# Shortening the layer-0 software pipeline by one step: new lags, list/count/split/deal reordered across engines, layer-norm staging shifted, and the prefix-sum PSUM slot moved

A Trainium2 kernel in raw Bass, reviewed for correctness before it was run.

## The reference

~~~python
import numpy as np
import jax
import jax.numpy as jnp
def _softmax(x, axis=-1):
    return jax.nn.softmax(x, axis=axis)
def _gelu(x):
    return jax.nn.gelu(x, approximate=True)
def _silu(x):
    return jax.nn.silu(x)
def _sigmoid(x):
    return jax.nn.sigmoid(x)
def _layernorm(x, axis=-1, eps=1e-05):
    m = jnp.mean(x, axis=axis, keepdims=True)
    v = jnp.var(x, axis=axis, keepdims=True)
    return (x - m) / jnp.sqrt(v + eps)
def _scatter_add(tgt, idx, src, axis=0):
    return tgt.at[idx].add(src)
def _segment_sum(src, seg, n):
    return jax.ops.segment_sum(src, seg, n)
kernel_name = 'mk_adj_preln_d2_adj_r2_6a01e2'
def setup_inputs(seed: int=0):
    np.random.seed(seed)
    _w = jnp.asarray
    def _rec_inputs():
        import jax
        import jax.numpy as jnp
        _gk = jax.random.key(seed)
        x = -0.0005207 + 1.001 * jax.random.normal(jax.random.fold_in(_gk, 1), (8192, 128), jnp.float32)
        _a = jax.random.bernoulli(jax.random.fold_in(_gk, 2), 0.000488281, (8192, 8192))
        _a = jnp.logical_or(_a, jnp.swapaxes(_a, -1, -2))
        _a = jnp.logical_or(_a, jnp.eye(8192, dtype=bool))
        adj = _a.astype(jnp.int32)
        return (x, adj)
    x, adj = _rec_inputs()
    def _L0_gnn_setup():
        import jax, jax.numpy as jnp
        import numpy as np
        ALPHA = 0.2
        NEG_INF = -9000000000000000.0
        key = jax.random.key(seed)
        k1, k2, k3, k4 = jax.random.split(key, 4)
        N, F_in, F_out = (4096, 128, 128)
        x = jax.random.normal(k1, (N, F_in), dtype=jnp.float32)
        adj = jax.random.randint(k2, (N, N), 0, 2, dtype=jnp.int32)
        W = jax.random.normal(k3, (F_in, F_out), dtype=jnp.float32) * (1.0 / np.sqrt(F_in))
        a = jax.random.normal(k4, (2 * F_out, 1), dtype=jnp.float32) * 0.05
        return {'x': x, 'adj': adj, 'W': W, 'a': a}
    _L0_gnn_all = _L0_gnn_setup()
    _L0_gnn_in = {k: v for k, v in _L0_gnn_all.items() if k in ('W', 'a')}
    del _L0_gnn_all
    def _L1_gnn_setup():
        import math
        import jax, jax.numpy as jnp
        import numpy as np
        N = 4096
        F_IN = 128
        F_OUT = 128
        key = jax.random.key(seed)
        ks = jax.random.split(key, 9)
        s = 1.0 / math.sqrt(F_IN)
        return {'x': jax.random.normal(ks[0], (N, F_IN), dtype=jnp.float32), 'adj': jax.random.randint(ks[1], (N, N), 0, 2, dtype=jnp.int32), 'Wq': jax.random.uniform(ks[2], (F_OUT, F_IN), jnp.float32, -s, s), 'bq': jax.random.uniform(ks[3], (F_OUT,), jnp.float32, -s, s), 'Wk': jax.random.uniform(ks[4], (F_OUT, F_IN), jnp.float32, -s, s), 'bk': jax.random.uniform(ks[5], (F_OUT,), jnp.float32, -s, s), 'Wv': jax.random.uniform(ks[6], (F_OUT, F_IN), jnp.float32, -s, s), 'bv': jax.random.uniform(ks[7], (F_OUT,), jnp.float32, -s, s)}
    _L1_gnn_all = _L1_gnn_setup()
    _L1_gnn_in = {k: v for k, v in _L1_gnn_all.items() if k in ('Wq', 'bq', 'Wk', 'bk', 'Wv', 'bv')}
    del _L1_gnn_all
    return {'x': x, 'adj': adj, 'L0_gnn_W': _L0_gnn_in['W'], 'L0_gnn_a': _L0_gnn_in['a'], 'L1_gnn_Wq': _L1_gnn_in['Wq'], 'L1_gnn_bq': _L1_gnn_in['bq'], 'L1_gnn_Wk': _L1_gnn_in['Wk'], 'L1_gnn_bk': _L1_gnn_in['bk'], 'L1_gnn_Wv': _L1_gnn_in['Wv'], 'L1_gnn_bv': _L1_gnn_in['bv']}
def reference(x, adj, L0_gnn_W, L0_gnn_a, L1_gnn_Wq, L1_gnn_bq, L1_gnn_Wk, L1_gnn_bk, L1_gnn_Wv, L1_gnn_bv):
    import jax
    import jax.numpy as jnp
    def _L0_gnn_ref(x, adj, W, a):
        import jax, jax.numpy as jnp
        import numpy as np
        ALPHA = 0.2
        NEG_INF = -9000000000000000.0
        h = x @ W
        F_out = h.shape[1]
        a1 = a[:F_out, 0]
        a2 = a[F_out:, 0]
        s1 = h @ a1
        s2 = h @ a2
        e = jax.nn.leaky_relu(s1[:, None] + s2[None, :], negative_slope=ALPHA)
        scores = jnp.where(adj > 0, e, NEG_INF)
        attention = jax.nn.softmax(scores, axis=1)
        h_prime = attention @ h
        return jax.nn.elu(h_prime)
    def _L1_gnn_ref(x, adj, Wq, bq, Wk, bk, Wv, bv):
        import math
        import jax, jax.numpy as jnp
        import numpy as np
        N = 4096
        F_IN = 128
        F_OUT = 128
        q = x @ Wq.T + bq
        k = x @ Wk.T + bk
        v = x @ Wv.T + bv
        d = q.shape[-1]
        scores = q @ k.T / jnp.sqrt(jnp.asarray(d, q.dtype))
        neg = jnp.asarray(-9000000000000000.0, scores.dtype)
        scores = jnp.where(adj > 0, scores, neg)
        attention = jax.nn.softmax(scores, axis=-1)
        att = attention @ v
        return jax.nn.elu(att)
    h = jnp.maximum(_layernorm(x, axis=-1), 0.0)
    x = x + _L0_gnn_ref(h, adj, L0_gnn_W, L0_gnn_a)
    h = jnp.maximum(_layernorm(x, axis=-1), 0.0)
    x = x + _L1_gnn_ref(h, adj, L1_gnn_Wq, L1_gnn_bq, L1_gnn_Wk, L1_gnn_bk, L1_gnn_Wv, L1_gnn_bv)
    return x
_drawn_inputs = setup_inputs
def setup_inputs(seed=0):
    import zlib
    import numpy as np
    out = dict(_drawn_inputs(seed))
    spreads = {}
    factors = {'L1_gnn_Wq': 4.857, 'L1_gnn_bq': 8.0, 'L1_gnn_Wk': 4.468, 'L1_gnn_bk': 8.0}
    for name, (base, spread) in spreads.items():
        noise = np.random.default_rng([zlib.crc32(name.encode()), seed]).standard_normal(out[name].shape)
        drawn = base * np.exp(spread * noise) if base else spread * noise
        out[name] = jnp.asarray(drawn.astype(out[name].dtype))
    for name, factor in factors.items():
        out[name] = (out[name] * factor).astype(out[name].dtype)
    return out
~~~

## The kernel before

This version passed the check below.

Parts that the change does not touch are left out, as marked.

~~~python
from contextlib import ExitStack
import concourse.bass as bass
from concourse import mybir
P = 128
F32 = mybir.dt.float32
F16 = mybir.dt.float16
BF16 = mybir.dt.bfloat16
I32 = mybir.dt.int32
U32 = mybir.dt.uint32
U16 = mybir.dt.uint16
ALU = mybir.AluOpType
ACT = mybir.ActivationFunctionType
AX = mybir.AxisListType
NEG = -9000000000000000.0
ALPHA = 0.2
EPS = 1e-05
SEGS = 16
PLACE = 64
PARTS = 8
WORDS = 8 * PARTS
DEPTH = 3
ROUND = 1.5 * 2 ** 29
SLOTS = 24
REGULAR = 6
OVER = SLOTS - REGULAR
OWN = 1 + REGULAR
CHUNKS = 3
ROWS = OWN + CHUNKS
QCOLS = CHUNKS * 128
GROUP = 4
QUARTERS = 4
WIDTH = 132
LISTED = 129
DEALT = 155
def two_layer_graph_attention(nc, x, adj, W, a, Wq, bq, Wk, bk, Wv, bv, out):
    N, D = x.shape
    assert D == P and N == SEGS * 512
    T = N // P
    G = T // GROUP
    SCALE = float(D) ** -0.5
    DE = D + 1
    QUARTER = N // QUARTERS
    x_tiles = x.rearrange("(t p) d -> p t d", p=P)
    out_tiles = out.rearrange("(t p) d -> p t d", p=P)
    col = lambda v: v.rearrange("(p o) -> p o", o=1)
    table0 = nc.dram_tensor("table0", [N + 1, WIDTH], F32, kind="Internal").ap()
    table1 = nc.dram_tensor("table1", [N + 1, D], F32, kind="Internal").ap()
    with ExitStack() as ctx:
        ARENA = 53000
        arena = ctx.enter_context(nc.sbuf_tensor("arena", [P, ARENA], F32))
        psum = ctx.enter_context(nc.psum_tensor("psum", [P, 8, 512], F32))
        sem = lambda name: ctx.enter_context(nc.semaphore(name))
        top = [0]
        def place(shape, dt=F32):
            count = 1
            for n in shape:
                count *= n
            words = -(-count * (2 if dt in (BF16, F16, U16) else 4) // 4)
            words += words % 2
            v = arena[:, top[0]:top[0] + words]
# ... lines 61 to 70 left out
        X = place([T, D])
# ... lines 72 to 109 left out
        S = place([2, 1 + SLOTS])
# ... lines 111 to 198 left out
        wpmax = place([QUARTERS])
        wnmax = place([1])
        wrsum = place([1])
        wrrec = place([1])
        wAT = place([P])
        wz = place([D])
        wzneg = place([D])
        wzexp = place([D])
        wzpos = place([D])
        bank = lambda n: psum[:, n, :]
        V = [bank(0), bank(1)]
        deal_ps = [bank(2 + k)[:, 0:CHUNKS * DEALT].rearrange("p (c k) -> p c k", c=CHUNKS) for k in range(2)]
        acc_ps = [bank(4), bank(5)]
        by_slot_ps = [bank(6)[:, 32 * k:32 * k + OVER] for k in range(2)]
        max_ps = [bank(6)[:, 64 + 8 * k:64 + 8 * k + CHUNKS] for k in range(2)]
        ends_ps = bank(7)[:, 0:2]
        bad_ps = bank(7)[0:1, 104:105]
        own_ps = [bank(k)[:, 0:CHUNKS * P].rearrange("p (c q) -> p c q", c=CHUNKS) for k in range(2)]
        uq_ps = [bank(2 + k)[:, 0:CHUNKS * DE].rearrange("p (c d) -> p c d", c=CHUNKS) for k in range(2)]
        h_col_ps = bank(7)[:, 0:P]
        u_ps = bank(7)[:, 128:128 + DE]
        accT_ps = [bank(4 + k)[:, 256:256 + P] for k in range(2)]
        o_ps = [bank(4 + k)[:, 384:384 + D] for k in range(2)]
        consts_in = sem("consts_in")
        x_in = [sem(f"x_in{k}") for k in range(4)]
        diag_in = sem("diag_in")
        pool_consts = sem("pool_consts")
        dve_consts = sem("dve_consts")
        spread_done = sem("spread_done")
        w_turned = sem("w_turned")
        w_turned_sb = sem("w_turned_sb")
# ... lines 230 to 335 left out
        w_at_done = sem("w_at_done")
        w_o_done = sem("w_o_done")
        w_z_done = sem("w_z_done")
        w_zneg_done = sem("w_zneg_done")
        w_zpos_done = sem("w_zpos_done")
        w_zexp_done = sem("w_zexp_done")
        w_y_done = sem("w_y_done")
        w_x_done = sem("w_x_done")
        WCH = 512
        WCHUNKS = N // WCH
        PER_QUARTER = max(QUARTER // WCH, 1)
        WTILES = WCH // P
        wpsS = [bank(0), bank(1)]
        wpsT = [bank(2), bank(3)]
        block = ctx.enter_context(nc.Block())
        PICK, LATE, DONE = 3, 6, 7
        PAIRS = T // 2
        UNITS = T // 2
        def live(t, lag):
            return not isinstance(t, int) or 0 <= t - lag < T
        def at_least(eng, what, n):
            if not isinstance(n, int) or n > 0:
                eng.wait_ge(what, n)
        def unrolled(body, end):
            for g in range(end):
                body(g)
        def bodies(eng, body, lo, hi, end):
            for g in range(lo):
                body(g)
            with eng.Fori(lo, hi) as g:
                body(g)
            for g in range(hi, end):
                body(g)
        def counted(eng, n, body):
            body(0, True)
            with eng.Fori(1, n) as i:
                body(i, False)
        def groups(eng, body):
            body(0, True, G == 1)
            with eng.Fori(1, G - 1) as g:
                body(g, False, False)
            body(G - 1, False, True)
        one = lambda v: v.rearrange("p (o k) -> p o k", o=1)
        @block.sync
        def _(sp):
            for k in range(4):
                sp.dma_start(X[:, 16 * k:16 * k + 16, :], x_tiles[:, 16 * k:16 * k + 16, :]).then_inc(x_in[k], 16)
            def load_adj(tile, k, q):
                sp.dma_start(adj_sb[:, k, q, :], adj[bass.ds(tile * P, P), q * QUARTER:(q + 1) * QUARTER])\
                  .then_inc(adj_in[k][q], 16)
            for n, w in enumerate((W, Wq, Wk, Wv)):
# ... lines 387 to 393 left out
            def load_self(v, k):
                sp.dma_start(Gt[:, k, 0, :], table0[bass.ds(v * P + 1, P), :]).then_inc(self_in[k], 16)
            def load_group(g):
                for b in range(GROUP):
                    s = g * GROUP + b
                    if live(s, -2):
                        for q in range(QUARTERS):
                            sp.wait_ge(mask_done, QUARTERS * s + q + 1)
                            load_adj(s + 2, b % 2, q)
                    if isinstance(s, int) and s == 5:
                        sp.wait_ge(zeros_in, 32)
                        for k in range(4):
                            sp.wait_ge(table0_in[k], 16 * UNITS // 4)
                        load_self(0, 0)
                    if not isinstance(s, int) or 5 <= s < T + 4:
                        at_least(sp, summed, s - 7)
                        load_self(s - 4, b)
                    if b == 2 and (not isinstance(g, int) or 0 <= g - 3 < G):
                        sp.wait_ge(stage_done, (g - 2) * GROUP)
                        sp.dma_start(table1[1:N + 1, :].rearrange("(t p) d -> p t d", p=P)
                                     [:, bass.ds((g - 3) * GROUP, GROUP), :], stage[:, :, :]).then_inc(table1_in, 16)
            bodies(sp, load_group, 4, 15, 19)
            sp.wait_ge(flag_done, 1)
            whole = sp.value_load(flag[0:1, 0:1], min_val=0, max_val=1)
            with sp.If(whole > 0):
                sp.wait_ge(x_done, T)
                sp.wait_ge(stage_done, T)
                sp.wait_ge(table1_in, 16 * G)
                sp.dma_start(X[:, :, :], x_tiles).then_inc(w_x_again, 16)
                for layer in range(2):
                    def load_whole(t, first):
                        for q in range(QUARTERS):
                            if layer or not first:
                                sp.wait_ge(w_adj_used[q], t + layer * T)
                            elif q == 0:
                                sp.wait_ge(w_x_again, 16)
                            sp.dma_start(wadj[:, q, :], adj[bass.ds(t * P, P), q * QUARTER:(q + 1) * QUARTER])\
                              .then_inc(w_adj_in[q], 16)
                    counted(sp, T, load_whole)
# ... lines 433 to 435 left out
            with sp.Else():
                sp.wait_ge(table1_in, 16 * G)
                def write_out(g):
                    sp.wait_ge(x_done, T + (g + 1) * GROUP)
                    sp.dma_start(out_tiles[:, bass.ds(g * GROUP, GROUP), :], X[:, bass.ds(g * GROUP, GROUP), :])\
                      .then_inc(out_written, 16)
                def own_rows(g):
                    for b in range(GROUP):
                        t = g * GROUP + b
                        sp.wait_ge(summed, T + t - 3)
                        sp.dma_start(Gt[:, b, 0, 0:D], table1[bass.ds(t * P + 1, P), :]).then_inc(self_in[b], 16)
                    if not isinstance(g, int) or g >= 2:
                        write_out(g - 2)
# ... lines 449 to 453 left out
        def _(pool):
# ... lines 455 to 473 left out
            nc.gpsimd.iota(iota_q[:, :], pattern=[[P, CHUNKS]], base=0, channel_multiplier=1,
                           allow_small_or_imprecise_dtypes=True).then_inc(pool_consts, 1)
            pool.wait_ge(pool_consts, 15)
            pool.dma_start(table0[0:1, :], zeros).then_inc(zeros_in, 16)
# ... lines 478 to 485 left out
            for v in range(T):
                if v >= GROUP:
                    pool.wait_ge(summed, v - 3)
                pool.wait_ge(idx_done, v + 1)
                for c in range(ROWS - 1):
# ... lines 491 to 495 left out
            with pool.If(whole > 0):
                for layer in range(2):
                    with pool.Fori(0, WCHUNKS) as i:
                        pool.wait_ge(w_h_done, (i + 1) * WTILES + layer * T)
                        nc.gpsimd.tensor_copy(wH[:, bass.ds(i * WTILES, WTILES), :], wstage[:, :, :]).then_inc(w_h_kept, 1)
                    pool.wait_ge(w_ht_done, (layer + 1) * WCHUNKS)
                    def copy_rows(i, first):
                        if layer or not first:
                            pool.wait_ge(w_u_done, i + layer * T)
                        nc.gpsimd.tensor_copy(wrows[:, :], wHT[:, bass.ds(i * P, P)]).then_inc(w_rows_done, 1)
                    counted(pool, T, copy_rows)
            with pool.Else():
                pool.wait_ge(summed, T)
                nc.gpsimd.memset(Gt[:, :, :, D:DE], 1.0).then_inc(ones_in_rows, 1)
                pool.wait_ge(ones_in_rows, 1)
                pool.wait_ge(table1_in, 16 * G)
                for t in range(T):
                    pool.wait_ge(summed, T + t - 3)
                    for c in range(ROWS - 1):
                        pool.indirect_dma_start(Gt[:, t % GROUP, c + 1, 0:D], None, table1,
# ... lines 516 to 518 left out
        def _(dve):
# ... lines 520 to 525 left out
            nc.vector.tensor_copy(ident16[:, :], ident[:, :]).then_inc(dve_consts, 1)
            nc.vector.tensor_copy(upto[:, :], hT[:, 0, 0:P]).then_inc(dve_consts, 1)
            nc.vector.tensor_scalar(iota_odd[:, :], mine[:, 0, :], 2.0, 1.0, ALU.mult, ALU.add).then_inc(dve_consts, 1)
            nc.vector.tensor_scalar(place16[:, :], h_rows.rearrange("p a b d -> p (a b d)"), -(PLACE - 1) / 2, None, ALU.add)\
# ... lines 530 to 537 left out
            DVE_CONSTS = 9 + SEGS
# ... lines 539 to 597 left out
            def extract(t, b, n):
# ... lines 599 to 601 left out
                if n == PARTS - 1:
                    ins.then_inc(top_done, 1)
            DECODE = 11
            def decode(pair, k, tile):
                step = [0]
                def done(ins):
                    ins.then_inc(decoded, 1)
                    step[0] += 1
                def after(n):
                    dve.wait_ge(decoded, DECODE * pair + n)
                flat = words[:, k, :, :].rearrange("p n w -> p (n w)")
                high = lambda v: v.bitcast(U16).rearrange("p (n w h) -> p n w h", n=2, h=2)[:, :, :, 1]
                dve.wait_ge(top_done, tile + 2)
                done(nc.vector.tensor_scalar(moved[:, :], flat, ROUND, None, ALU.add))
                after(1)
# ... lines 617 to 643 left out
                assert step[0] == DECODE, step
            def list_tile(tile, pair):
                k, to = tile % 2, dealt[:, tile % GROUP, LISTED:LISTED + SLOTS]
                dve.wait_ge(decoded, DECODE * (pair + 1))
                nc.vector.max(cand[:, k, WORDS:WORDS + 8], second[:, :, k, :]).then_inc(second_done, 1)
                dve.wait_ge(second_done, tile + 1)
                now = cand[:, k, :]
                for n in range(SLOTS // 8):
                    nc.vector.max(to[:, 8 * n:8 * n + 8], now).then_inc(list_top, 1)
                    if n + 1 < SLOTS // 8:
# ... lines 654 to 656 left out
                        now = cand2[:, n, :]
            def count(tile, r, pair):
                at = bass.ds(tile, 2)
                dve.wait_ge(list_top, SLOTS // 8 * (tile + 2))
                nc.vector.tensor_scalar(is_listed[:, :, :], dealt[:, r:r + 2, LISTED:LISTED + SLOTS], 0.0, None, ALU.is_gt)\
                  .then_inc(count_done, 1)
                dve.wait_ge(count_done, 4 * pair + 1)
                nc.vector.tensor_reduce(count_all[:, at], is_listed[:, :, :], AX.X, ALU.add).then_inc(count_done, 1)
                dve.wait_ge(count_done, 4 * pair + 2)
                nc.vector.tensor_scalar(over16[:, :], count_all[:, at], -float(REGULAR), 0.0, ALU.add, ALU.max)\
                  .then_inc(count_done, 1)
                nc.vector.tensor_scalar(len_all[:, at], count_all[:, at], -float(REGULAR), 0.0, ALU.add, ALU.max)\
                  .then_inc(count_done, 1)
                nc.vector.tensor_copy(dealt[:, r:r + 2, P:DEALT:DEALT - 1 - P], self_s1[:, at, :]).then_inc(count_kept, 1)
            def split(tile, r, pair):
                at = bass.ds(tile, 2)
                dve.wait_ge(ends_done, pair + 1)
                nc.vector.tensor_tensor(dealt[:, r:r + 2, LISTED + SLOTS], ends_ps, over16[:, :], ALU.subtract).then_inc(split_done, 1)
                nc.vector.scalar_tensor_tensor(out=mid_all[:, at], in0=ends_ps, scalar=-2.0, in1=over16[:, :],
                                               op0=ALU.mult, op1=ALU.add).then_inc(split_done, 1)
                nc.vector.tensor_scalar(end_all[:, at], ends_ps, 1.0, None, ALU.mult).then_inc(split_done, 1)
            def mark(v, b):
                dve.wait_ge(dist_done, v + 1)
                nc.vector.tensor_scalar(mine[:, b, :], dist[:, b % 2, :], len_all[:, v:v + 1], None, ALU.is_lt)\
                  .then_inc(mine_done, 1)
            PICK_STEPS = 5
# ... lines 683 to 721 left out
            def maxima(tt, k):
# ... lines 723 to 725 left out
                dve.wait_ge(s_done, 2 * tt + 2)
                nc.vector.tensor_reduce(neg_max[:, k, :], S[:, k, :], AX.X, ALU.max, negate=True).then_inc(max_done, 1)
            def below(tt, k):
                dve.wait_ge(max_spread, tt + 1)
# ... lines 730 to 743 left out
            def total(tt, k, width):
                dve.wait_ge(acc_done, tt + 1)
                dve.wait_ge(chained, OWN * (tt + 1))
                nc.vector.tensor_tensor(acc_sb[:, k, 0:width], acc_ps[k][:, 0:width], acc_sb[:, k, 0:width], ALU.add)\
                  .then_inc(summed, 1)
                dve.wait_ge(summed, tt + 1)
                nc.vector.reciprocal(rinv[:, k, :], acc_sb[:, k, width - 1:width]).then_inc(rinv_done, 1)
            def finish(w, tt, k):
# ... lines 752 to 759 left out
            def measure(w, b):
                dve.wait_ge(x_done, w + 1)
                nc.vector.bn_stats(stats[:, b, :], X[:, bass.ds(w, 1), :]).then_inc(stats_done, 1)
            def moments(g):
                def after(n):
# ... lines 765 to 775 left out
            def polish(g):
# ... lines 777 to 780 left out
                after(6)
                nc.vector.scalar_tensor_tensor(out=m_sq[:, :], in0=m_var[:, :], scalar=EPS, in1=m_sq[:, :],
                                               op0=ALU.add, op1=ALU.mult).then_inc(moment1, 1)
                after(7)
                nc.vector.tensor_scalar(m_sq[:, :], m_sq[:, :], -0.5, 1.5, ALU.mult, ALU.add).then_inc(moment1, 1)
                after(8)
                at_least(dve, stage_done, g * GROUP)
                nc.vector.tensor_tensor(m_rstd[:, :], m_root[:, :], m_sq[:, :], ALU.mult).then_inc(moment1, 1)
                after(9)
                nc.vector.scalar_tensor_tensor(out=m_shift[:, :], in0=m_sum[:, :], scalar=-0.5, in1=m_rstd[:, :],
                                               op0=ALU.mult, op1=ALU.mult).then_inc(shift_done, 1)
            def survey(g):
                for b in range(GROUP):
                    t = g * GROUP + b
                    u, v, w = t - LATE, t - PICK, t - DONE
                    if b % 2 and live(t, 3):
                        split(t - 3, (t - 3) % GROUP, (t - 3) // 2)
                    if live(t, -1):
                        at_least(dve, packed, t)
                        hide_diag(t + 1, (b + 1) % 2)
                    if live(t, LATE):
                        score0(u, u % 2, u % GROUP, u // GROUP + 1)
                    if live(t, DONE):
                        weigh(w, w % 2, w % GROUP)
                    if live(t, PICK):
                        mark(v, v % GROUP)
                    for n in range(PARTS):
                        if n < OWN and live(t, DONE):
                            add_slot(w, w % 2, w % GROUP, n, D + 3)
                        if live(t, 0):
                            extract(t, b, n)
                    if live(t, LATE):
                        maxima(u, u % 2)
                    if live(t, DONE):
                        total(w, w % 2, D + 3)
                    if t < 3:
                        for i in range(12 * t, min(12 * t + 12, UNITS)):
                            keep_turned(i)
                            if i:
                                keep_rows(i - 1)
                        if t == 2:
                            keep_rows(UNITS - 1)
                    if live(t, PICK):
                        pick(v, v % GROUP)
                    if live(t, 1):
                        pair = (t - 1) // 2
                        if b % 2:
                            decode(pair, pair % 2, t - 1)
                        list_tile(t - 1, pair)
                        if b % 2 == 0:
                            count(t - 2, (t - 2) % GROUP, pair)
                    if live(t, DONE):
                        finish(w, w, w % 2)
                        measure(w, w % GROUP)
                    if live(t, LATE):
                        below(u, u % 2)
                    if b == 3 and 0 <= g - 2 < G:
                        polish(g - 2)
                    if b == 2 and 0 <= g - 2 < G:
                        moments(g - 2)
                    if t == T + 3:
                        judge()
                    if t == T + 5:
                        dve.wait_ge(bad_summed, 1)
                        nc.vector.tensor_scalar(flag[0:1, :], bad_ps, 0.5, None, ALU.is_gt).then_inc(flag_done, 1)
            def judge():
                dve.wait_ge(mask_done, QUARTERS * T)
                dve.wait_ge(split_done, 3 * PAIRS)
                nc.vector.tensor_reduce(sums[:, :], sum_all[:, :, :], AX.X, ALU.add).then_inc(bad_done, 1)
                nc.vector.tensor_tensor(counts[:, :], count_all[:, :], self_s1[:, :, 0], ALU.add).then_inc(bad_done, 1)
                nc.vector.tensor_scalar(is_over[:, :], end_all[:, :], float(QCOLS), None, ALU.is_gt).then_inc(bad_done, 1)
                dve.wait_ge(bad_done, 2)
                nc.vector.tensor_tensor(sums[:, :], sums[:, :], counts[:, :], ALU.not_equal).then_inc(bad_done, 1)
                nc.vector.tensor_scalar(is_bare[:, :], counts[:, :], 1.0, None, ALU.is_lt).then_inc(bad_done, 1)
                dve.wait_ge(bad_done, 5)
                nc.vector.tensor_reduce(bad[:, 0:1], sums[:, :], AX.X, ALU.max).then_inc(bad_done, 1)
# ... lines 857 to 863 left out
            with dve.If(whole > 0):
                def moments(nth):
                    with dve.Fori(0, T) as i:
                        dve.sem_inc(in_step, 1)
                        nc.vector.bn_stats(stats_w[:, bass.ds(i, 1), :], X[:, bass.ds(i, 1), :]).then_inc(w_stats_done, 1)
                    dve.wait_ge(w_stats_done, nth * T)
                    nc.vector.tensor_tensor(gap_w[:, :], stats_w[:, :, 1], stats_w[:, :, 4], ALU.subtract).then_inc(w_gap_done, 1)
# ... lines 871 to 885 left out
                for layer in range(2):
# ... lines 887 to 892 left out
                    with dve.Fori(0, WCHUNKS) as i:
                        dve.wait_ge(w_h_turned, i + 1 + layer * WCHUNKS)
                        nc.vector.tensor_copy(wHT[:, bass.ds(i * WCH, WCH)], wpsT[0]).then_inc(w_ht_done, 1)
                    with dve.Fori(0, T) as i:
                        t = i + base
                        dve.wait_ge(w_u_done, t + 1)
                        nc.vector.tensor_scalar(wcbias[:, :], bank(7)[:, 0:1], mix_bias[:, layer, D:DE],
                                                1.0 if layer == 0 else SCALE, ALU.add, ALU.mult).then_inc(w_cbias_done, 1)
                        for q in range(QUARTERS):
                            piece = wS[:, q * QUARTER:(q + 1) * QUARTER]
# ... lines 903 to 995 left out
        def _(act):
            flat = adj.rearrange("n m -> (n m)")
            act.dma_start(diag[:, :], flat[0:N * N:N + 1].rearrange("(t p) -> p t", p=P),
                          allow_slow_non_contiguous=True).then_inc(diag_in, 16)
            act.preload_act_table_set("natural_log_exp_and_others")
            act.wait_ge(pool_consts, 15)
# ... lines 1002 to 1022 left out
            def post(tt, k, src):
                act.wait_ge(rinv_done, tt + 1)
                nc.scalar.activation(pos[:, k, :], src, ACT.Relu, scale=rinv[:, k, :])
                nc.scalar.activation(zexp[:, k, :], src, ACT.Exp, scale=rinv[:, k, :]).then_inc(post_done, 1)
            def prob_rows(tt, k):
                act.wait_ge(max_done, tt + 1)
                nc.scalar.activation(p10[:, k, 0:OWN], S[:, k, 0:OWN], ACT.Exp, bias=neg_max[:, k, :]).then_inc(p_done, 1)
            def prob_over(tt, k):
                act.wait_ge(gap_done, tt + 1)
                nc.scalar.activation(p10[:, k, OWN:ROWS], gap[:, k, :], ACT.Exp).then_inc(p_done, 1)
            def survey(g):
                for b in range(GROUP):
                    t = g * GROUP + b
                    u, v, w = t - LATE, t - PICK, t - DONE
                    def quarter(q):
                        m = t + 2 if q == 0 else t + 1
                        if m < T:
                            if q == 0:
                                act.wait_ge(packed, m - 1)
                            read_quarter(m, m % 2, q, m // 2 + 1)
                    if live(t, DONE):
                        prob_over(w, w % 2)
                    if live(t, PICK):
                        act.wait_ge(split_done, 3 * (v // 2 + 1))
                        at_least(act, mine_done, v - 1)
                        measure_spans(v)
                    quarter(1)
                    quarter(2)
                    if live(t, PICK):
                        act.wait_ge(deal_done, v + 1)
                        nc.scalar.activation(owned_list[:, v % GROUP, :, :], deal_ps[v % 2], ACT.Identity).then_inc(owned_done, 1)
                    if live(t, LATE):
                        prob_rows(u, u % 2)
                    if live(t, DONE):
                        post(w, w % 2, acc_sb[:, w % 2, 0:D])
                    quarter(3)
                    if t < 3:
                        for i in range(12 * t, min(12 * t + 12, UNITS)):
                            start_rows(i)
                    if b == 3 and 0 <= g - 2 < G:
                        act.wait_ge(moment1, 9 * (g - 2) + 5)
                        nc.scalar.activation(m_root[:, :], m_var[:, :], ACT.Ln, bias=eps[:, 0:1]).then_inc(root_done, 1)
                        act.wait_ge(root_done, 2 * (g - 2) + 1)
                        nc.scalar.activation(m_root[:, :], m_root[:, :], ACT.Exp, scale=-0.5).then_inc(root_done, 1)
                    if b < 2 and 0 <= g - 3 < G:
                        if b == 0:
                            act.wait_ge(shift_done, g - 2)
                            at_least(act, table1_in, 16 * (g - 3))
                        for n in (2 * b, 2 * b + 1):
                            nc.scalar.activation(stage[:, n:n + 1, :], X[:, bass.ds((g - 3) * GROUP + n, 1), :], ACT.Relu,
                                                 bias=m_shift[:, n:n + 1], scale=m_rstd[:, n:n + 1]).then_inc(stage_done, 1)
                    quarter(0)
            unrolled(survey, 19)
            act.wait_ge(flag_done, 1)
            whole = act.value_load(flag[0:1, 0:1], min_val=0, max_val=1)
            with act.If(whole > 0):
                def rows_h(m, to, signal):
                    nc.scalar.activation(to, X[:, bass.ds(m, 1), :], ACT.Relu, bias=shift_w[:, bass.ds(m, 1)],
                                         scale=rstd_w[:, bass.ds(m, 1)]).then_inc(signal, 1)
                for layer in range(2):
                    base = layer * T
                    def freed(i, layer=layer):
                        act.wait_ge(w_h_kept, i + layer * WCHUNKS)
                        act.wait_ge(w_h_turned, i + layer * WCHUNKS)
                    act.wait_ge(w_var_done, 2 * layer + 2)
                    nc.scalar.activation(sd_w[:, :], var_w[:, :], ACT.Sqrt, bias=eps[:, 0:1]).then_inc(w_sd_done, 1)
                    act.wait_ge(w_shift_done, layer + 1)
                    def stage_group(g, first, last):
                        if layer or not first:
                            freed(g)
                        for b in range(GROUP):
                            rows_h(g * GROUP + b, wstage[:, b:b + 1, :], w_h_done)
                    groups(act, stage_group)
                    with act.Fori(0, T) as i:
# ... lines 1097 to 1101 left out
                        for c in range(WCHUNKS):
                            act.wait_ge(w_s_done, WCHUNKS * t + c + 1)
                            nc.scalar.activation(wS[:, c * WCH:(c + 1) * WCH], wpsS[c % 2], ACT.Identity,
                                                 bias=wcbias[:, 0:1], scale=1.0 if layer == 0 else SCALE).then_inc(w_s_moved, 1)
                        act.wait_ge(w_nmax_done, t + 1)
                        nc.scalar.activation(wS[:, :], wS[:, :], ACT.Exp, bias=wnmax[:, 0:1], accum_out=wrsum[:, 0:1])\
# ... lines 1108 to 1159 left out
        def _(pe):
# ... lines 1161 to 1171 left out
            nc.tensor.matmul(bank(4)[:, 0:DE], wq_sb, wk_bk[:, :], start=True, stop=True)
            nc.tensor.matmul(bank(5)[:, 0:DE], spread[:, 0, :], wk_bk[:, :], start=True, stop=True).then_inc(mixed, 1)
            pe.wait_ge(dve_consts, 9 + SEGS)
            def pack(tile, k, segments):
                for s in segments:
                    if s % 4 == 0:
                        pe.wait_ge(mask_done, QUARTERS * tile + s // 4 + 1)
                    nc.tensor.matmul(V[k], shifted[:, s, :], mask[:, k, s * 512:(s + 1) * 512], start=(s == 0), stop=False)
            def pack_end(tile, k, n, seg):
# ... lines 1181 to 1183 left out
                nc.tensor.matmul(V[k][:, n * P:(n + 1) * P], hide, off_diag[:, k, :], start=False, stop=False)
                nc.tensor.matmul(V[k], ones16[0:1, :], place16[0:1, :], start=False, stop=True).then_inc(packed, 1)
            pack(0, 0, range(SEGS))
            pack_end(0, 0, 0, 0)
# ... lines 1188 to 1209 left out
            def spread_max(tt, k, r):
                pe.wait_ge(max_done, tt + 1)
                for c in range(CHUNKS):
                    last = nc.tensor.matmul(max_ps[k][:, c:c + 1], mine[:, r, c * P:(c + 1) * P], neg_max[:, k, :],
                                            start=True, stop=True)
                last.then_inc(max_spread, 1)
            def sum_up(tt, k, r, width):
                pe.wait_ge(weighted_done, tt + 1)
                for c in range(CHUNKS):
                    last = nc.tensor.matmul(acc_ps[k][:, 0:width], weighted[:, c, :], Gt[:, r, OWN + c, 0:width],
                                            start=(c == 0), stop=(c == CHUNKS - 1))
                last.then_inc(acc_done, 1)
            def survey(g):
                for b in range(GROUP):
                    t = g * GROUP + b
                    u, v, w = t - LATE, t - PICK, t - DONE
                    if live(t, LATE):
                        scatter(u, u % 2, u % GROUP)
                    if live(t, PICK):
                        pe.wait_ge(mine_done, v + 1)
                        at_least(pe, owned_done, v - 1)
                        for c in range(CHUNKS):
                            last = nc.tensor.matmul(deal_ps[v % 2][:, c, :], mine[:, v % GROUP, c * P:(c + 1) * P],
                                                    dealt[:, v % GROUP, :], start=True, stop=True)
                        last.then_inc(deal_done, 1)
                    if live(t, DONE):
                        at_least(pe, summed, w - 1)
                        sum_up(w, w % 2, w % GROUP, D + 3)
                    if live(t, -1):
                        at_least(pe, top_done, t)
                        pack(t + 1, (b + 1) % 2, range(0, 8))
                    if live(t, LATE):
                        spread_max(u, u % 2, u % GROUP)
                    if live(t, -1):
                        pack(t + 1, (b + 1) % 2, range(8, SEGS))
                        pack_end(t + 1, (b + 1) % 2, (b + 1) % GROUP, g + (b + 1) // GROUP)
                    if t < 3:
                        for i in range(12 * t, min(12 * t + 12, UNITS)):
                            turn_rows(i)
                            if i:
                                project_rows(i - 1)
                        if t == 2:
                            project_rows(UNITS - 1)
                    if b % 2 == 0 and live(t, 2):
                        pe.wait_ge(count_done, 4 * (t // 2))
                        nc.tensor.matmul(ends_ps, upto[:, :], over16[:, :], start=True, stop=True).then_inc(ends_done, 1)
                    if t == T + 4:
                        pe.wait_ge(bad_done, 9)
                        nc.tensor.matmul(bank(7)[:, 104:105], ones[:, 0:P], bad_row[:, :], start=True, stop=True)\
                          .then_inc(bad_summed, 1)
            unrolled(survey, 19)
            pe.wait_ge(flag_done, 1)
            whole = pe.value_load(flag[0:1, 0:1], min_val=0, max_val=1)
            with pe.If(whole > 0):
                for layer in range(2):
                    base = layer * T
                    def turn_chunk(i, first):
                        pe.wait_ge(w_h_done, (i + 1) * WTILES + base)
                        if layer or not first:
                            pe.wait_ge(w_ht_done, i + layer * WCHUNKS)
                        for n in range(WTILES):
# ... lines 1271 to 1275 left out
                    with pe.Fori(0, T) as i:
                        t = i + base
                        pe.wait_ge(w_rows_done, t + 1)
                        nc.tensor.matmul(bank(6)[:, 0:P], mix[:, layer, 0:D], wrows[:, :], start=True, stop=True)
                        nc.tensor.matmul(bank(7)[:, 0:1], wrows[:, :], mix[:, layer, D:DE], start=True, stop=True)\
                          .then_inc(w_u_done, 1)
                        pe.wait_ge(w_ut_done, t + 1)
# ... lines 1283 to 1310 left out
            with pe.Else():
                def attend(g):
                    for b in range(GROUP):
# ... lines 1314 to 1336 left out
                        if live(t, 4):
                            pe.wait_ge(accT_done, t - 3)
                            nc.tensor.matmul(o_ps[k], accT[:, k, :], proj[:, 1, :], start=True, stop=False)
                            nc.tensor.matmul(o_ps[k], ones[0:1, 0:P], bvrow[0:1, :], start=False, stop=True).then_inc(o_done, 1)
                        if live(t, 0):
                            pe.wait_ge(h_col_sb, t + 1)
                            nc.tensor.matmul(u_ps, h_col[:, b % 2, :], mix[:, 1, :], start=True, stop=True).then_inc(u_done, 1)
                        if live(t, 2):
                            spread_max(T + t - 2, k, r)
                unrolled(attend, G + 1)
_INS = ['x', 'adj', 'L0_gnn_W', 'L0_gnn_a', 'L1_gnn_Wq', 'L1_gnn_bq', 'L1_gnn_Wk', 'L1_gnn_bk', 'L1_gnn_Wv', 'L1_gnn_bv']
_OUTS = [((8192, 128), 'float32')]
def kernel(**inputs):
# ... lines 1350 to 1355 left out
    for name in _INS:
        a = _np.ascontiguousarray(inputs[name])
        arrays[f"in_{name}_dram"] = a
        args.append(nc.dram_tensor(f"in_{name}_dram", a.shape, _mybir.dt.from_np(a.dtype), kind="ExternalInput").ap())
    for i, (shape, dtype) in enumerate(_OUTS):
        dt = _mybir.dt.from_np(_np.dtype(dtype))
        args.append(nc.dram_tensor(f"out_{i}_dram", shape, dt, kind="ExternalOutput").ap())
# ... lines 1363 to 1366 left out
~~~

## The change

The survey loop runs tiles through pack, extract, list, count, split, mark, deal, pick, gather, score and sum with fixed lags between stages. The change cuts every later lag by one step (`PICK, LATE, DONE = 2, 5, 6`) by decoding, listing and counting both tiles of a pair at the end of the odd step. The prefix-sum matmul and `split` then run early in the following even step. `mark` moves into the extract loop and the deal matmul moves behind the first half of the next pack, so that engines wait less on each other. The second layer norm and its table store move one step earlier to match, and `ends_ps` moves to bank 6.

~~~diff
--- before.py
+++ after.py
@@ -31,8 +31,9 @@
 QUARTERS = 4
 WIDTH = 132
 LISTED = 129
 DEALT = 155
+MARK = 4
 def two_layer_graph_attention(nc, x, adj, W, a, Wq, bq, Wk, bk, Wv, bv, out):
     N, D = x.shape
     assert D == P and N == SEGS * 512
     T = N // P
@@ -210,9 +211,9 @@
         deal_ps = [bank(2 + k)[:, 0:CHUNKS * DEALT].rearrange("p (c k) -> p c k", c=CHUNKS) for k in range(2)]
         acc_ps = [bank(4), bank(5)]
         by_slot_ps = [bank(6)[:, 32 * k:32 * k + OVER] for k in range(2)]
         max_ps = [bank(6)[:, 64 + 8 * k:64 + 8 * k + CHUNKS] for k in range(2)]
-        ends_ps = bank(7)[:, 0:2]
+        ends_ps = bank(6)[:, 96:98]
         bad_ps = bank(7)[0:1, 104:105]
         own_ps = [bank(k)[:, 0:CHUNKS * P].rearrange("p (c q) -> p c q", c=CHUNKS) for k in range(2)]
         uq_ps = [bank(2 + k)[:, 0:CHUNKS * DE].rearrange("p (c d) -> p c d", c=CHUNKS) for k in range(2)]
         h_col_ps = bank(7)[:, 0:P]
@@ -347,9 +348,9 @@
         WTILES = WCH // P
         wpsS = [bank(0), bank(1)]
         wpsT = [bank(2), bank(3)]
         block = ctx.enter_context(nc.Block())
-        PICK, LATE, DONE = 3, 6, 7
+        PICK, LATE, DONE = 2, 5, 6
         PAIRS = T // 2
         UNITS = T // 2
         def live(t, lag):
             return not isinstance(t, int) or 0 <= t - lag < T
@@ -407,9 +408,9 @@
                         load_self(0, 0)
                     if not isinstance(s, int) or 5 <= s < T + 4:
                         at_least(sp, summed, s - 7)
                         load_self(s - 4, b)
-                    if b == 2 and (not isinstance(g, int) or 0 <= g - 3 < G):
+                    if b == 1 and (not isinstance(g, int) or 0 <= g - 3 < G):
                         sp.wait_ge(stage_done, (g - 2) * GROUP)
                         sp.dma_start(table1[1:N + 1, :].rearrange("(t p) d -> p t d", p=P)
                                      [:, bass.ds((g - 3) * GROUP, GROUP), :], stage[:, :, :]).then_inc(table1_in, 16)
             bodies(sp, load_group, 4, 15, 19)
@@ -792,24 +793,24 @@
             def survey(g):
                 for b in range(GROUP):
                     t = g * GROUP + b
                     u, v, w = t - LATE, t - PICK, t - DONE
-                    if b % 2 and live(t, 3):
-                        split(t - 3, (t - 3) % GROUP, (t - 3) // 2)
                     if live(t, -1):
                         at_least(dve, packed, t)
                         hide_diag(t + 1, (b + 1) % 2)
                     if live(t, LATE):
                         score0(u, u % 2, u % GROUP, u // GROUP + 1)
                     if live(t, DONE):
                         weigh(w, w % 2, w % GROUP)
-                    if live(t, PICK):
-                        mark(v, v % GROUP)
+                    if b % 2 == 0 and live(t, PICK):
+                        split(v, v % GROUP, v // 2)
                     for n in range(PARTS):
                         if n < OWN and live(t, DONE):
                             add_slot(w, w % 2, w % GROUP, n, D + 3)
                         if live(t, 0):
                             extract(t, b, n)
+                        if n == MARK and live(t, PICK):
+                            mark(v, v % GROUP)
                     if live(t, LATE):
                         maxima(u, u % 2)
                     if live(t, DONE):
                         total(w, w % 2, D + 3)
@@ -821,24 +822,23 @@
                         if t == 2:
                             keep_rows(UNITS - 1)
                     if live(t, PICK):
                         pick(v, v % GROUP)
-                    if live(t, 1):
-                        pair = (t - 1) // 2
-                        if b % 2:
-                            decode(pair, pair % 2, t - 1)
-                        list_tile(t - 1, pair)
-                        if b % 2 == 0:
-                            count(t - 2, (t - 2) % GROUP, pair)
                     if live(t, DONE):
                         finish(w, w, w % 2)
                         measure(w, w % GROUP)
                     if live(t, LATE):
                         below(u, u % 2)
-                    if b == 3 and 0 <= g - 2 < G:
+                    if b == 2 and 0 <= g - 2 < G:
                         polish(g - 2)
-                    if b == 2 and 0 <= g - 2 < G:
+                    if b == 1 and 0 <= g - 2 < G:
                         moments(g - 2)
+                    if b % 2 and live(t, 0):
+                        pair = t // 2
+                        decode(pair, pair % 2, t - 1)
+                        list_tile(t - 1, pair)
+                        list_tile(t, pair)
+                        count(t - 1, (t - 1) % GROUP, pair)
                     if t == T + 3:
                         judge()
                     if t == T + 5:
                         dve.wait_ge(bad_summed, 1)
@@ -1041,13 +1041,13 @@
                                 act.wait_ge(packed, m - 1)
                             read_quarter(m, m % 2, q, m // 2 + 1)
                     if live(t, DONE):
                         prob_over(w, w % 2)
+                    quarter(1)
                     if live(t, PICK):
                         act.wait_ge(split_done, 3 * (v // 2 + 1))
                         at_least(act, mine_done, v - 1)
                         measure_spans(v)
-                    quarter(1)
                     quarter(2)
                     if live(t, PICK):
                         act.wait_ge(deal_done, v + 1)
                         nc.scalar.activation(owned_list[:, v % GROUP, :, :], deal_ps[v % 2], ACT.Identity).then_inc(owned_done, 1)
@@ -1058,19 +1058,20 @@
                     quarter(3)
                     if t < 3:
                         for i in range(12 * t, min(12 * t + 12, UNITS)):
                             start_rows(i)
-                    if b == 3 and 0 <= g - 2 < G:
+                    if b == 2 and 0 <= g - 2 < G:
                         act.wait_ge(moment1, 9 * (g - 2) + 5)
                         nc.scalar.activation(m_root[:, :], m_var[:, :], ACT.Ln, bias=eps[:, 0:1]).then_inc(root_done, 1)
                         act.wait_ge(root_done, 2 * (g - 2) + 1)
                         nc.scalar.activation(m_root[:, :], m_root[:, :], ACT.Exp, scale=-0.5).then_inc(root_done, 1)
-                    if b < 2 and 0 <= g - 3 < G:
-                        if b == 0:
-                            act.wait_ge(shift_done, g - 2)
-                            at_least(act, table1_in, 16 * (g - 3))
-                        for n in (2 * b, 2 * b + 1):
-                            nc.scalar.activation(stage[:, n:n + 1, :], X[:, bass.ds((g - 3) * GROUP + n, 1), :], ACT.Relu,
+                    f = g - 2 if b == 3 else g - 3
+                    if b in (0, 3) and 0 <= f < G:
+                        if b == 3:
+                            act.wait_ge(shift_done, f + 1)
+                            at_least(act, table1_in, 16 * f)
+                        for n in ((0, 1) if b == 3 else (2, 3)):
+                            nc.scalar.activation(stage[:, n:n + 1, :], X[:, bass.ds(f * GROUP + n, 1), :], ACT.Relu,
                                                  bias=m_shift[:, n:n + 1], scale=m_rstd[:, n:n + 1]).then_inc(stage_done, 1)
                     quarter(0)
             unrolled(survey, 19)
             act.wait_ge(flag_done, 1)
@@ -1224,21 +1225,24 @@
                     t = g * GROUP + b
                     u, v, w = t - LATE, t - PICK, t - DONE
                     if live(t, LATE):
                         scatter(u, u % 2, u % GROUP)
+                    if b % 2 == 0 and live(t, PICK):
+                        pe.wait_ge(count_done, 4 * (v // 2 + 1))
+                        nc.tensor.matmul(ends_ps, upto[:, :], over16[:, :], start=True, stop=True).then_inc(ends_done, 1)
+                    if live(t, DONE):
+                        at_least(pe, summed, w - 1)
+                        sum_up(w, w % 2, w % GROUP, D + 3)
+                    if live(t, -1):
+                        at_least(pe, top_done, t)
+                        pack(t + 1, (b + 1) % 2, range(0, 8))
                     if live(t, PICK):
                         pe.wait_ge(mine_done, v + 1)
                         at_least(pe, owned_done, v - 1)
                         for c in range(CHUNKS):
                             last = nc.tensor.matmul(deal_ps[v % 2][:, c, :], mine[:, v % GROUP, c * P:(c + 1) * P],
                                                     dealt[:, v % GROUP, :], start=True, stop=True)
                         last.then_inc(deal_done, 1)
-                    if live(t, DONE):
-                        at_least(pe, summed, w - 1)
-                        sum_up(w, w % 2, w % GROUP, D + 3)
-                    if live(t, -1):
-                        at_least(pe, top_done, t)
-                        pack(t + 1, (b + 1) % 2, range(0, 8))
                     if live(t, LATE):
                         spread_max(u, u % 2, u % GROUP)
                     if live(t, -1):
                         pack(t + 1, (b + 1) % 2, range(8, SEGS))
@@ -1249,11 +1253,8 @@
                             if i:
                                 project_rows(i - 1)
                         if t == 2:
                             project_rows(UNITS - 1)
-                    if b % 2 == 0 and live(t, 2):
-                        pe.wait_ge(count_done, 4 * (t // 2))
-                        nc.tensor.matmul(ends_ps, upto[:, :], over16[:, :], start=True, stop=True).then_inc(ends_done, 1)
                     if t == T + 4:
                         pe.wait_ge(bad_done, 9)
                         nc.tensor.matmul(bank(7)[:, 104:105], ones[:, 0:P], bad_row[:, :], start=True, stop=True)\
                           .then_inc(bad_summed, 1)
~~~

## The check

The check is the build for the chip, then a run in the instruction-level simulator with its race detector on. The run must end, and the outputs must be finite and agree with the reference within bounds. The ways it can end:

A. it passes
B. a data race: two accesses to the same memory (SBUF, PSUM or DRAM) that nothing orders, a PSUM bank conflict among them
C. a semaphore race: a wait that different increments can meet, or an increment or clear that is not ordered with a wait and can change what the wait sees
D. deadlock or hang: instructions wait on each other for ever, whether the build finds the cycle, the simulator stops, or the run times out
E. NaN or inf turns up in an output or on the way
F. wrong values: finite, but they differ from the reference by more than the check allows
G. a read of memory that was never written or still holds another tile's data, or an access out of bounds
H. the build refuses the kernel: no space, an operand or instruction that the hardware rules do not allow, or a check of the builder such as low-precision accumulation
I. the chip stops the program with an error

## The review, before the run

PICK, LATE and DONE all drop by one, so distances among them are unchanged. The new risk is between these stages and the `t` stages, in the reordering inside a step, and in bank 6.

**Bank 6.** It now holds `by_slot_ps`, `max_ps` and `ends_ps`. The Trainium skill's "PSUM — Partial Sum Buffer" page makes any overlap of two engines in one bank and quadrant an error, even at disjoint columns.
- The ends matmul at even t waits `count_done, 4 * (v // 2 + 1)`. That count ends DVE step t-1, after `maxima` and `below`, so earlier DVE reads are done.
- In step t, DVE meets `split` (waits `ends_done`) before `maxima`.
- The next PE write to bank 6 is `spread_max`, which waits `max_done`, issued after `split`.
- At t=2 and t=4 nothing is LATE. The next ends matmul follows a later count, and `scatter(0)` needs `score0(0)` from DVE step 5.
- `start=True` of the ends matmul follows `scatter` in PE order, so no accumulation group is open.

**Counts.** Count runs at odd t=1..63, ends and split at even t=2..64: 32 each. `count_done` gains 4 per pair and `split_done` 3, matching `judge`. `count` waits `list_top` 3(t+1), and both lists precede it.

**over16, dealt, mine, owned_list.**
- `over16` is rewritten at t+2, after `split` at t+1 waited for the matmul.
- `dealt[t%4]` is relisted at step t; its old tile t-4 was dealt at t-2. `pick(t-4)` must have waited for the copied list.
- `mark(v)` overwrites `mine` of v-4, whose last reader `spread_max(v-4)` was waited for by `below` at step v+1.
- `owned_list` is rewritten after `deal_done`, hence after `mark(v)`, hence after `weigh(v-4)` in the same DVE step.
- `len_all` reaches `mark` through count, ends and split.
- `cand2` is reused at once by the second `list_tile`, but each `max` has its own increment and the order of increments is unchanged.

**Deadlock, one even step.**
- PE runs scatter, ends, sum_up, half a pack, deal. That half pack needs quarters 0 and 1 of tile t+1.
- ACT now runs `quarter(1)` before the split wait, so PE reaches deal.
- DVE `mark` waits for `measure_spans`, which needs `split` and, by `mine_done`, an earlier step's `mark`. ACT then waits for deal, and `quarter(3)` follows. No cycle.
- `score0(0)` at step 5 needs `load_self(0)` at SP step 5, behind mask tile 5, which ACT finishes in step 4. No cycle.

**Layer norm.**
- `measure` at step 4g+1 covers tile 4(g-2)+3, so `moments` at b=1 has its group.
- Ln/Exp and `polish` are at b=2. Stage is at b=3 with `shift_done, f + 1`, then b=0.
- The SP store at b=1 waits for `stage_done` 4(g-2), produced by ACT step 4g.
- The last group has moments at t=69, stage at 71 and 72, store at g=18, inside 19 groups. `table1_in` protects `stage`; `stage_done` protects `m_rstd`.

**Least trusted: step t=2.** Deal and mark for tile 0 and split for tiles 0 and 1 now share the step with `turn_rows(24..31)`, whose banks and buffers are not shown.
- If those use banks 2/3, `turn_rows(24)` must wait for ACT's `start_rows(24)`, which follows ACT's read of `deal_ps[0]`.
- If they use 6/7, PE has already waited for `mine_done`, which follows `split`'s read.
- DVE drained units through turn 23 and project 22 in step 1.
- An SBUF alias between the row buffers and `dist`, `mine` or `owned_list` cannot be excluded.
- `count(0)` at t=1 reads `self_s1` of tiles 0 and 1. If `keep_rows` writes it per unit, unit 0 was kept in step 0.

Shapes, dtypes and arithmetic are unchanged.

Chances: A 0.75, B 0.11, C 0.02, D 0.05, E 0.01, F 0.03, G 0.02, H 0.01, I 0.00.

Forecast: A.

## The result

The version passed the check. It also gave the right result on a Trainium2 chip.

## An earlier try

An earlier version of this change failed with a data race:

~~~text
RaceCondition: Single-core race (core 0)
READ(arena) without proper synchronization with prior op WRITE(arena) which is DVE instruction #225, but this READ is only synchronized with DVE instructions through #223.
Prior Instruction I-4881 : DVE TensorScalarPtr wait:S[top_done]>=2 out=[dt.float32@arena_set+49564:[[53000, 128], [1, 128]]] in=[dt.float32@arena_set+49308:[[53000, 128], [1, 128]], 805306368] op0=AluOpType.add reverse0=False op1=AluOpType.bypass reverse1=False apply_transpose=False is_tensor_scalar_addr=False is_scalar_tensor_tensor=False is_tensor_tensor_scan=False negate_second_output=False  update:S[decoded]++1
Current Instruction I-4883 : DVE TensorScalarPtr wait:S[decoded]>=1 out=[dt.float32@arena_set+49692:[[53000, 128], [1, 128]]] in=[dt.float32@arena_set+49564:[[53000, 128], [1, 128]], -805306368] op0=AluOpType.add reverse0=False op1=AluOpType.bypass reverse1=False apply_transpose=False is_tensor_scalar_addr=False is_scalar_tensor_tensor=False is_tensor_tensor_scan=False negate_second_output=False  update:S[decoded]++1
~~~

From that version to this one:

~~~diff
--- before.py
+++ after.py
@@ -815,43 +815,35 @@
                     if live(t, DONE):
                         total(w, w % 2, D + 3)
                     if t < 3:
                         for i in range(12 * t, min(12 * t + 12, UNITS)):
                             keep_turned(i)
                             if i:
                                 keep_rows(i - 1)
                         if t == 2:
                             keep_rows(UNITS - 1)
-                    if live(t, 1):
-                        pair = (t - 1) // 2
-                        if b % 2:
-                            decode(pair, pair % 2, t - 1)
-                        list_tile(t - 1, pair)
-                        if b % 2 == 0:
-                            count(t - 2, (t - 2) % GROUP, pair)
                     if live(t, PICK):
                         pick(v, v % GROUP)
                     if live(t, DONE):
                         finish(w, w, w % 2)
                         measure(w, w % GROUP)
                     if live(t, LATE):
                         below(u, u % 2)
                     if b == 2 and 0 <= g - 2 < G:
                         polish(g - 2)
                     if b == 1 and 0 <= g - 2 < G:
                         moments(g - 2)
                     if b % 2 and live(t, 0):
                         pair = t // 2
                         decode(pair, pair % 2, t - 1)
                         list_tile(t - 1, pair)
-                    if b % 2 == 0 and live(t, 1):
-                        list_tile(t - 1, pair)
-                        count(t - 2, (t - 2) % GROUP, pair)
+                        list_tile(t, pair)
+                        count(t - 1, (t - 1) % GROUP, pair)
                     if t == T + 3:
                         judge()
                     if t == T + 5:
                         dve.wait_ge(bad_summed, 1)
                         nc.vector.tensor_scalar(flag[0:1, :], bad_ps, 0.5, None, ALU.is_gt).then_inc(flag_done, 1)
             def judge():
                 dve.wait_ge(mask_done, QUARTERS * T)
                 dve.wait_ge(split_done, 3 * PAIRS)
                 nc.vector.tensor_reduce(sums[:, :], sum_all[:, :, :], AX.X, ALU.add).then_inc(bad_done, 1)
~~~

## Which parts matter

Each of these was run through the same check:

- the change without its part at lines 1049 to 1072 (from `quarter(1)`) of the kernel before: failed with a data race ("RaceCondition: Single-core race (core 0) / WRITE(arena) without proper synchronization with prior op WRITE(arena) which is Activation instruction #9, but this WRITE is only synchronized with Activation instructions through #7. / Prior Instruction I-14959 : ACT Activation wait:S[adj_in11]>=16 out=[dt.bfloat16@arena_set+89272:[[106000, 128], [1, 2048]], dt.float32@arena_set+9879:[[53000, 128], [1, 1]]] in=[dt.int32@arena_set+33372:[[53000, 128], [1, 2048]], 0, 1, 0] func=ActivationFunctionType.Relu  update:S[mask_done]++1")
- the change without its part at lines 1228 to 1255 (from `if live(t, PICK):`) of the kernel before: deadlocked ("DeadlockException: Deadlock detected! / simulate(): machine quiescent with 41 timeline(s) still parked — deadlock: /   core 0 I-102: parked on SemWait { wait: SyncWait { sync_type: semaphore, id: 136, ant_name: Some("mask_done"), wait_mode: sem_ge_imm, wait_value: Some(15), wait_reg: None }, receive_overhead_ns: 0 }")

## Why

**One decode per pair.** The steps shown inside `decode` are ordered among themselves by `dve.wait_ge(decoded, DECODE * pair + n)`, so a pair may add exactly 11.

The earlier try decided this. It kept the old block beside the new one. At t=1 the old block has pair (1-1)//2 = 0 and the new one has 1//2 = 0, so `decode(0, 0, 0)` was emitted twice. The printed writer waits for `top_done` >= 2, which is tile 0. The reader waits for `decoded` >= 1, which the first decode had already met. `assert step[0] == DECODE` counts within one call and cannot see a second call. The final version has one call, after the extract loop that raises `top_done` to t+1.

**The ends matmul before deal.** The run without the PE part decides this. Orders at t=2 (v=0):
- PE, old order: deal, half pack, and the ends matmul last.
- DVE: `split`, then `mark` inside the extract loop.
- ACT: `quarter(1)`, the `split_done` wait, `measure_spans`, `quarter(2)`.

Deal waits for `mine_done` 1, so for `mark`. `split` stands before `mark` and waits for `ends_done` 1. The ends matmul stands behind deal on PE, so the cycle closes.

The printed `mask_done` 15 fits. Tiles 0 to 2 give 12, and tile 3's `quarter(0)` and `quarter(1)` give 14. ACT then stops at `split_done`, before `quarter(2)`. SP wants 4*3+2+1 = 15 at s=3. PE also waits for 15 in tile 3's pack, but it is still at deal. In the full change PE meets the ends matmul first. It waits for `count_done` 4, which `count` completes at t=1.

**Each mask quarter written once.** The run without the ACT part from line 1049 raced write against write. The prior write waits for `adj_in11` and carries `mask_done`, which fits quarter 1 of tile 1 at t=0. The likely reading is that the inserted `quarter(1)` stayed while the old one was not removed, so it ran twice. The second instruction is not printed. The full change has one call.

**List and count.** Both `list_tile` calls precede `count`, whose wait is 3(t+1): 6 at t=1, from two lists of three `max`. Listing after `count` would leave DVE waiting for itself (not run).

**Bank 6.** The ends matmul waits for a `count` that stands after `below` in DVE step t-1. `split` reads the result before `maxima`, and `spread_max` waits for `max_done`. The run without the PE part left the matmul at the end of the PE step; it deadlocked, so it shows nothing about a conflict in bank 6.

**Self rows.** `score0(u)` is at step u+5 and `load_self(u)` at SP step u+4 (step 5 for u = 0). That load needs `summed` u-3, reached in DVE step u+2.

**Layer norm.** Group f is complete at step 4f+9, so `moments` at b=1 follows its last `measure`. Staging runs at 4f+11 and 4f+12, and the store follows with `stage_done` 4(f+1). The wait `table1_in, 16 * f` covers the previous store. A wait for 16(f+1) would make staging wait for its own store (not run).

**Not settled.** No run isolates the move to bank 6, the place of `mark`, or the new staging steps. The ACT run failed before staging mattered. The bodies of `scatter`, `pick`, `turn_rows`, `project_rows` and `measure_spans` are left out, so who else uses banks 6 and 7 early on rests on the clean check.

## On a chip

The version was also run on a Trainium2 chip and gave the right result. By the Trainium skill's "PSUM — Partial Sum Buffer" page, two engines meeting in one bank and quadrant raise an error and can spoil the data, so the sharing in bank 6 must hold at every timing, and one run samples few. Nothing shown gives a run time, so any gain in speed is open.

## The review in hindsight

The forecast was right. The deciding step was the walk through one even step: "PE runs scatter, ends, sum_up, half a pack, deal". That order is what the run without the PE part removed, and that run deadlocked. The review also named t=2 as the least trusted step, and the counted `mask_done` value puts that deadlock there, though the review's worry there was about hidden banks and buffers.

One gap is real. The review counted `count_done` and `split_done` but never `decoded`, although the change moves the only shown call of `decode`. The line `dve.wait_ge(decoded, DECODE * pair + n)` makes the number of calls per pair decisive, and the earlier try failed there.

One sentence holds as written but does not show that the move was needed: "ACT now runs `quarter(1)` before the split wait, so PE reaches deal." On the lines shown, the ends matmul stands before the half pack. The old ACT order would therefore still get `split`, then `quarter(1)`, then the half pack and deal. The move looks like a matter of waiting time, which is not run.

The argument on bank 6 leans on bodies that are left out. The clean check supports its result but does not isolate it.

## What to carry to other kernels

When pipeline lags shrink, write down each engine's order within one step and check that every producer stands ahead of the waits that now depend on it in that same step. Here the ends matmul behind deal closed a cycle at the first step where both were live.
When a block is moved, check that the old copy is gone. Where waits compare a semaphore with an absolute count per pair, a second emission can meet its waits early, which here showed up as a race; an assertion inside one call does not see it.
